# A change to a kernel

A Trainium2 kernel in raw Bass. Each change is traced through the code before it is run; then its result is given, and at the end why.

## The inputs

From the reference program:

~~~python
kernel_name = 'mk_seq_postln_d1_jaxref_r4_702da6'
_drawn_inputs = setup_inputs
def setup_inputs(seed: int=0):
    np.random.seed(seed)
    _w = jnp.asarray
    def _L0_attn_setup():
        import jax, jax.numpy as jnp
        import numpy as np
        B, T, D = (4, 512, 256)
        def ste_sign(x):
            return jax.lax.stop_gradient(jnp.sign(x) - x) + x
        key = jax.random.key(seed)
        kx, kq, kk, kv = jax.random.split(key, 4)
        return {'x': jax.random.normal(kx, (B, T, D), dtype=jnp.float32), 'bv_q': jax.random.normal(kq, (D,), dtype=jnp.float32) * 0.02, 'bv_k': jax.random.normal(kk, (D,), dtype=jnp.float32) * 0.02, 'bv_v': jax.random.normal(kv, (D,), dtype=jnp.float32) * 0.02}
    _L0_attn_in = _L0_attn_setup()
    def _L0_ffn_setup():
        import math
        import jax, jax.numpy as jnp
        import numpy as np
        CAPACITY_FACTOR = 1.25
        key = jax.random.key(seed)
        ks = jax.random.split(key, 5)
        B, S, H, F, E = (4, 1024, 256, 256, 32)
        scale_in = 1.0 / math.sqrt(H)
        scale_mid = 1.0 / math.sqrt(F)
        return {'x': jax.random.normal(ks[0], (B, S, H), dtype=jnp.float32), 'w_router': jax.random.normal(ks[1], (H, E), dtype=jnp.float32) * scale_in, 'w_gate': jax.random.normal(ks[2], (E, H, F), dtype=jnp.float32) * scale_in, 'w_up': jax.random.normal(ks[3], (E, H, F), dtype=jnp.float32) * scale_in, 'w_down': jax.random.normal(ks[4], (E, F, H), dtype=jnp.float32) * scale_mid}
    _L0_ffn_in = _L0_ffn_setup()
    _d = {'L0_attn_x': _L0_attn_in['x'], 'L0_attn_bv_q': _L0_attn_in['bv_q'], 'L0_attn_bv_k': _L0_attn_in['bv_k'], 'L0_attn_bv_v': _L0_attn_in['bv_v'], 'L0_ffn_w_router': _L0_ffn_in['w_router'], 'L0_ffn_w_gate': _L0_ffn_in['w_gate'], 'L0_ffn_w_up': _L0_ffn_in['w_up'], 'L0_ffn_w_down': _L0_ffn_in['w_down']}
    _x0 = _d['L0_attn_x']
    _d['L0_attn_x'] = jax.random.normal(jax.random.fold_in(jax.random.key(seed), 1), (4, 2048, 256), dtype=_x0.dtype)
    del _x0
    return _d
def setup_inputs(seed=0):
    import zlib
    import numpy as np
    out = dict(_drawn_inputs(seed))
    spreads = {}
    factors = {}
    for name, (base, spread) in spreads.items():
        noise = np.random.default_rng([zlib.crc32(name.encode()), seed]).standard_normal(out[name].shape)
        drawn = base * np.exp(spread * noise) if base else spread * noise
        out[name] = jnp.asarray(drawn.astype(out[name].dtype))
    for name, factor in factors.items():
        out[name] = (out[name] * factor).astype(out[name].dtype)
    return out
~~~

## The kernel

This version passes the check below. Parts that the changes do not touch are left out, as marked.

~~~python
from contextlib import ExitStack
import numpy as np
import concourse.bass as bass
from concourse import mybir
ALU = mybir.AluOpType
ACT = mybir.ActivationFunctionType
AX_X = mybir.AxisListType.X
F32 = mybir.dt.float32
F32R = mybir.dt.float32r
BF16 = mybir.dt.bfloat16
U32 = mybir.dt.uint32
P = 128
EPS = 1e-5
MASKED = -30000.0
SKIP = 65536.0
NOBODY = 1 << 20
GT = 4
GQ = GT * P
WRING = 5
SB = 4
PV = SB
SUM = {0: (4, 4), 1: (10, 13), 2: (25, 25), 3: (41, 41)}
STATS = {3: 3, 0: 7, 1: 16, 2: 26}
NORM = {3: (6, 6, 7, 7), 0: (11, 11, 12, 13), 1: (21, 22, 23, 23), 2: (29, 31, 31, 31)}
TURN = {3: 6, 0: 11, 1: 20, 2: 30}
COPY = {3: 8, 0: 16, 1: 27, 2: 33}
ROUTE = {3: 8, 0: 15, 1: 25, 2: 31}
PICK = {3: 9, 0: 19, 1: 27, 2: 34}
COUNT = {3: 9, 0: 18, 1: 27, 2: 34}
EXPS = {3: 12, 0: 20, 1: 29, 2: 38}
PLACE = {3: 12, 0: 23, 1: 31, 2: 38}
GATE = {3: (13, 16), 0: (20, 21), 1: (28, 30), 2: (38, 39)}
AHEAD = (0, 1)
SIGN = {2: 3, 3: 19, 0: 27, 1: 32}
PREP = {2: 3, 3: 16, 0: 25, 1: 34}
QUERY = {2: 6, 3: 19, 0: 30, 1: 39}
KEY = {1: (1, 4), 2: (10, 10), 3: (20, 22), 0: (37, 38)}
VHIGH = {2: 13, 3: 27, 0: 33, 1: 39}
def kernel_body(nc, x, bv_q, bv_k, bv_v, w_router, w_gate, w_up, w_down, out):
    B, T, D = x.shape
    E, _, F = w_gate.shape
    NT = B * T // P
    NG = T // GQ
    DC, FC = D // P, F // P
    N_TOK = B * T
    CAP = -(-5 * N_TOK // (4 * E))
    ROW = D + 2
    CT = -(-CAP // P)
    CFULL = CAP // P
    CREST = CAP - CFULL * P
    SLOTS = E * CAP
    ZR = 2
    assert NG == 4 and DC == 2 and FC == 2 and NT == 64 and CREST > 0 and E == 32
    STEPS = [(g, j) for g in range(NG) for j in range(GT * g + GT)]
    OFF = [0, 4, 12, 24]
    NS = len(STEPS)
    END = [OFF[g] + GT * g + GT for g in range(NG)]
    U = 4
    assert (E - 4) % U == 0
    out_rows = out.rearrange("b t d -> (b t) d")
    buf = nc.dram_tensor("expert_rows", [SLOTS, ROW], F32)
    buf_rows = buf.ap()
    with ExitStack() as ctx:
        def sb(name, shape, dt):
            return ctx.enter_context(nc.sbuf_tensor(name, shape, dt))
        def sem(name):
            return ctx.enter_context(nc.semaphore(name))
        ps = ctx.enter_context(nc.psum_tensor("ps", [P, 8, 512], F32))
# ... lines 69 to 73 left out
        iota_d = sb("iota_d", [P, GT, E], F32)
# ... lines 75 to 93 left out
        small = sb("small", [P, 8, GT], F32)
        xrow = sb("xrow", [P, 2, GT, ROW], F32)
        alone = sb("alone", [P, 2, GT, D], F32)
        x1_t = sb("x1_t", [P, DC, GQ], F32)
        top = sb("top", [P, GT], F32)
        cand = sb("cand", [P, GT, E], F32)
        topd = sb("topd", [P, GT], F32)
        hot = sb("hot", [P, 2, GT + 1, E], BF16)
        below = sb("below", [P, GT, E], F32)
        sg = sb("sg", [P, 2, GT, E], F32)
        quot = sb("quot", [P, GT, E], F32)
        pm = sb("pm", [P, GT, E], F32)
        over = sb("over", [P, GT], F32)
        rt = sb("rt", [P, 6, GT], F32)
        slot = sb("slot", [P, 2, GT], U32)
        raw = xall[:, 0:6 * U, :].rearrange("p (s k) f -> p s k f", k=6)
        w_h, w_l = (v_hl[:, n, 0:4 * 2, :].rearrange("p (s k) f -> p s k f", s=2) for n in range(2))
        r_flat = hl_ring[:, :, :, :].rearrange("p a r t -> p (a r t)")
        XN = DC * CAP
        x_h, x_l = (r_flat[:, n * 2 * XN:(n + 1) * 2 * XN].rearrange("p (s k t) -> p s k t", s=2, t=CAP)
                    for n in range(2))
        HN = FC * CAP
# ... lines 116 to 119 left out
        RO = CT * ROW
# ... lines 121 to 159 left out
        logits_done = sem("logits_done")
        route_step = sem("route_step")
        hot_ready = sem("hot_ready")
        below_ready = sem("below_ready")
        sg_ready = sem("sg_ready")
        counts_done = sem("counts_done")
        pos_read = sem("pos_read")
        seen_ready = sem("seen_ready")
        over_ready = sem("over_ready")
        gate_step = sem("gate_step")
        gate_ready = sem("gate_ready")
        slot_ready = sem("slot_ready")
        tok_step = sem("tok_step")
        alone_ready = sem("alone_ready")
# ... lines 174 to 196 left out
        def atleast(eng, s, value, settle=False):
            if isinstance(value, int) and value <= 0:
                return
            if settle and not isinstance(value, int):
                value = eng.to_reg(value)
                eng.wait_ge(consts, 10)
            eng.wait_ge(s, value)
        block = ctx.enter_context(nc.Block())
        M0, M1 = 6, 7
        RN = 8
        def x1_by_act(G, tiles):
            return G * GT + (min(tiles, GT // 2) if isinstance(G, int) and G == B * NG - 1 else tiles)
        def cols(k):
            g, j = STEPS[k]
            return g, j, max(0, j - GT * g) * P
        @block.sync
        def _(sp):
            def load_x(b, q):
                src = x[b, q * GQ:(q + 1) * GQ, :].rearrange("(i p) d -> p i d", p=P)
                sp.dma_start(xall[:, bass.ds(b * (T // P) + GT * q, GT), :], src).then_inc(x_in[q], 16)
# ... lines 217 to 228 left out
            def store_alone(G, par):
                atleast(sp, alone_ready, G + 1)
                dst = out_rows[bass.ds(G * GQ, GQ), :].rearrange("(i p) d -> p i d", p=P)
                sp.dma_start(dst, alone[:, par, :, :]).then_inc(alone_out[par], 16)
# ... lines 233 to 238 left out
            def load_raw(e, s):
                for n, w in enumerate((w_gate, w_up, w_down)):
                    sp.dma_start(raw[:, s, 2 * n:2 * n + 2, :],
                                 w[e].rearrange("(c p) f -> p c f", p=P)).then_inc(raw_in[s], 16)
            def load_xs(e, s):
                rows = buf_rows[bass.ds(e * CAP, CAP), :]
                sp.dma_start(xs[:, s, 0:CFULL, :],
                             rows[0:CFULL * P, :].rearrange("(i p) w -> p i w", p=P)).then_inc(xs_in[s], 16)
                sp.dma_start(xs[0:CREST, s, CFULL, :], rows[CFULL * P:CAP, :]).then_inc(xs_in[s], 16)
            last = (B - 1) * NG
            for s in range(U):
# ... lines 250 to 273 left out
        def _(pool):
# ... lines 275 to 299 left out
            def values_signed(b, q):
                atleast(pool, x_in[q], (b + 1) * 16, settle=True)
                atleast(pool, v_ready, b * NG + q, settle=True)
                g_.tensor_tensor(v_f32, xall[:, bass.ds(b * (T // P) + GT * q, GT), :],
                                 bv_row[:, :].unsqueeze(1).broadcast_to([P, GT, D]), ALU.mult).then_inc(vs_ready, 1)
            def values_low(b, q):
                sl = slice(GT * q, GT * q + GT)
                atleast(pool, vh_ready, b * NG + q + 1, settle=True)
                g_.tensor_tensor(v_hl[:, 1, sl, :], v_f32, v_hl[:, 0, sl, :].bitcast(F32), ALU.subtract)\
                    .then_inc(v_ready, 1)
            def rstd(G, par):
# ... lines 311 to 314 left out
                var = mv[:, :, 1]
                g_.tensor_scalar(small[:, 0, :], var, EPS, None, ALU.add).then_inc(rstd_step, 1)
                g_.tensor_tensor(small[:, 6, :], mv[:, :, 0], mone[:, :], ALU.mult).then_inc(rstd_step, 1)
                atleast(pool, rstd_step, base + 2, settle=True)
                g_.tensor_tensor(small[:, 1, :], small[:, 0, :], mhalf[:, :], ALU.pow).then_inc(rstd_step, 1)
                atleast(pool, rstd_step, base + 3, settle=True)
                g_.tensor_tensor(small[:, 7, :], small[:, 6, :], small[:, 1, :], ALU.mult).then_inc(rstd_step, 1)
                g_.tensor_tensor(small[:, 2, :], var, small[:, 1, :], ALU.mult).then_inc(rstd_step, 1)
                atleast(pool, rstd_step, base + 5, settle=True)
                g_.tensor_tensor(small[:, 3, :], small[:, 2, :], small[:, 1, :], ALU.mult).then_inc(rstd_step, 1)
                atleast(pool, rstd_step, base + 6, settle=True)
                g_.tensor_scalar(small[:, 4, :], small[:, 3, :], EPS / 4, None, ALU.add).then_inc(rstd_step, 1)
                atleast(pool, rstd_step, base + 7, settle=True)
                g_.tensor_tensor(small[:, 5, :], small[:, 4, :], mhalf[:, :], ALU.pow).then_inc(rstd_step, 1)
            def rows_alone(G, half, par):
                atleast(pool, rstd_step, G * RN + RN, settle=True)
                atleast(pool, x1_ready, x1_by_act(G, GT), settle=True)
                atleast(pool, alone_out[par], half * 16, settle=True)
                g_.tensor_tensor(alone[:, par, :, :], xrow[:, par, :, 0:D],
                                 small[:, 5, :].unsqueeze(2).broadcast_to([P, GT, D]), ALU.mult)\
                    .then_inc(alone_ready, 1)
            def token_numbers(G, par):
                g_.tensor_copy(xrow[:, par, :, D + 1].bitcast(U32), tok[:, :]).then_inc(tok_step, 1)
                atleast(pool, tok_step, G * 2 + 1, settle=True)
                g_.tensor_scalar(tok[:, :], tok[:, :], float(GQ), None, ALU.add).then_inc(tok_step, 1)
                atleast(pool, tok_step, G * 2 + 2, settle=True)
            def scatter(G, par):
                atleast(pool, gate_ready, G + 1, settle=True)
                atleast(pool, slot_ready, G + 1, settle=True)
                for i in range(GT):
                    g_.indirect_dma_start(
                        out=buf_rows, out_offset=bass.IndirectOffsetOnAxis(ap=slot[:, par, i:i + 1], axis=0),
                        in_=xrow[:, par, i, :], in_offset=None, bounds_check=SLOTS - 1,
                        oob_is_err=False).then_inc(scattered[par], 16)
# ... lines 349 to 392 left out
            def numbers(R, n):
                e, p = R * U + n, n % 2
                atleast(pool, xs_in[n % U], 32 * (R + n // U + 1), settle=True)
                if n // 2 > 1 or not isinstance(R, int) or R > 0:
                    atleast(pool, os_out[p], 16 * CT * (R * (U // 2) + n // 2 - 1), settle=True)
                for t, rows in ((slice(0, CFULL), P), (slice(CFULL, CT), CREST)):
                    g_.tensor_copy(ids[0:rows, n % U, t], xs[0:rows, n % U, t, D + 1].bitcast(U32))\
                        .then_inc(ids_half, 1)
                atleast(pool, ids_half, 2 * e + 2, settle=True)
                pool.sem_inc(ids_ready, 1)
            def second_rstd(R, n):
                e, p = R * U + n, n % 2
                atleast(pool, zmv_ready, (e + 1) * CT, settle=True)
                g_.tensor_scalar(zrs[:, p, 0, :], zmv[:, p, :, 1], EPS / 4, None, ALU.add).then_inc(zr_step, 1)
                g_.tensor_tensor(zrs[:, p, 3, :], zmv[:, p, :, 0], mone[:, 0:CT], ALU.mult).then_inc(zr_step, 1)
                atleast(pool, zr_step, 3 * e + 2, settle=True)
                g_.tensor_tensor(zrs[:, p, 1, :], zrs[:, p, 0, :], mhalf[:, 0:CT], ALU.pow)\
                    .then_inc(zr_step, 1)
                atleast(pool, zr_step, 3 * e + 3, settle=True)
                g_.tensor_tensor(zrs[:, p, 2, :], zrs[:, p, 3, :], zrs[:, p, 1, :], ALU.mult)\
                    .then_inc(zrs_ready, 1)
            def store(R, n, tiles=range(CT)):
                e, p = R * U + n, n % 2
                atleast(pool, ids_ready, e + 1, settle=True)
                for t in tiles:
                    atleast(pool, os_ready, e * CT + t + 1, settle=True)
                    rows = P if t < CFULL else CREST
                    g_.indirect_dma_start(
                        out=out_rows, out_offset=bass.IndirectOffsetOnAxis(ap=ids[0:rows, n % U, t:t + 1], axis=0),
                        in_=o_s[0:rows, p, t, :], in_offset=None, bounds_check=N_TOK - 1,
                        oob_is_err=False).then_inc(os_out[p], 16)
# ... lines 424 to 430 left out
            def turn(R, n):
                if n >= 3:
                    store(R, n - 3, range(1))
                if n >= 2:
                    second_rstd(R, n - 2)
                numbers(R, n)
                if n >= 3:
                    store(R, n - 3, range(1, CT))
# ... lines 439 to 446 left out
            RL = (E - 4) // U
# ... lines 448 to 458 left out
        def _(act):
            s_ = nc.scalar
            act.wait_ge(consts, 10)
            s_.activation(spare[:, :], spare[:, :], ACT.Sigmoid).then_inc(table_ready, 1)
            act.wait_ge(small_in, 64)
            s_.activation(bsgn[:, :, :], bvec[:, :, :], ACT.Sign).then_inc(bsgn_ready, 1)
            s_.activation(bv_row[:, :], bv_row[:, :], ACT.Sign).then_inc(bsgn_ready, 1)
            act.wait_ge(bsgn_ready, 2)
            def signs(b, q):
                act.wait_ge(x_in[q], (b + 1) * 16)
                atleast(act, sgn_turned, b * NG + q)
                s_.activation(sgn[:, :, :], xall[:, bass.ds(b * (T // P) + GT * q, GT), :], ACT.Sign)\
                    .then_inc(sgn_ready, 1)
            def values_high(b, q):
                act.wait_ge(vs_ready, b * NG + q + 1)
                atleast(act, pv_done, (b - 1) * NS + OFF[3] + GT * q + GT)
                s_.activation(v_hl[:, 0, GT * q:GT * q + GT, :], v_f32, ACT.Copy).then_inc(vh_ready, 1)
            def keys(b, q, c):
                n = b * NG + q
                act.wait_ge(qt_ready, n + 1)
                s_.activation(k_t[:, c, q * GQ:(q + 1) * GQ], q_t[:, c, q * GQ:(q + 1) * GQ], ACT.Copy,
                              scale=qk_sgn[:, c:c + 1]).then_inc(kt_ready, 1)
            def weights(b, k):
                g, j, lo = cols(k)
                n = b * NS + k
                act.wait_ge(scores_ready, n + 1)
                atleast(act, pv_done, n - WRING + 1)
                s_.activation(hl_ring[:, 0, k % WRING, lo:GQ], ps[:, k % SB, lo:GQ], ACT.Sigmoid, scale=0.25)\
                    .then_inc(ah_ready, 1)
                s_.activation(ps[:, k % SB, lo:GQ], ps[:, k % SB, lo:GQ], ACT.Sigmoid, scale=0.25)\
                    .then_inc(a_ready, 1)
            def normalise(G, turn, par, tiles=range(GT)):
                act.wait_ge(rstd_step, G * RN + 4)
                atleast(act, scattered[par], turn * 16 * GT)
                for i in tiles:
                    s_.activation(xrow[:, par, i, 0:D], res[par][:, i, :], ACT.Identity,
                                  bias=small[:, 7, i:i + 1], scale=small[:, 1, i:i + 1]).then_inc(x1_ready, 1)
            def copy_x1t(G, chunks=range(DC)):
                act.wait_ge(x1_turned, G + 1)
                atleast(act, logits_done, G)
                for c in chunks:
                    s_.activation(x1_t[:, c, :], ps[:, M0 + c, :], ACT.Copy).then_inc(x1t_ready, 1)
            def gates(G):
                act.wait_ge(below_ready, G + 1)
                atleast(act, gate_ready, G)
                s_.activation(sg[:, 0, :, :], below[:, :, :], ACT.Sigmoid).then_inc(sg_ready, 1)
                s_.activation(sg[:, 1, :, :], below[:, :, :], ACT.Sigmoid, scale=-1.0).then_inc(sg_ready, 1)
            def high_weights(R, n):
                e, s, p = R * U + n, n % U, n % 2
                act.wait_ge(raw_in[s], 48 * (R + n // U + 1))
                atleast(act, gu_done, FC * (e - 1))
                atleast(act, wl_ready, e - 1)
                s_.activation(w_h[:, p, :, :], raw[:, s, 0:4, :], ACT.Copy).then_inc(wh_ready, 1)
            def batch(b, first, last):
                for k in range(NS):
# ... lines 514 to 555 left out
            act.wait_ge(table_ready, 1)
            s_.activation(spare[:, :], spare[:, :], ACT.Silu).then_inc(table_ready, 1)
            def high_x(R, n):
                e, p = R * U + n, n % 2
                act.wait_ge(xs_turned, e + 1)
                atleast(act, gu_done, FC * (e - 1))
                atleast(act, xl_ready, e - 1)
                s_.activation(x_h[:, p, :, :], ps[:, 0:DC, 0:CAP], ACT.Copy).then_inc(xh_ready, 1)
            def silu(R, n, f):
                e = R * U + n
                act.wait_ge(gu_done, FC * e + f + 1)
                atleast(act, h_ready, FC * (e - 1) + f + 1)
                s_.activation(act_s[:, f, :], ps[:, 2 + 2 * f, 0:CAP], ACT.Silu).then_inc(silu_ready, 1)
            def second_norm(R, n):
                e, p = R * U + n, n % 2
                act.wait_ge(zrs_ready, e + 1)
                atleast(act, os_out[p], 16 * CT * (R * (U // 2) + n // 2))
                for t in range(CT):
                    rows = P if t < CFULL else CREST
                    s_.activation(o_s[0:rows, p, t, :], z[0:rows, p, t, :], ACT.Identity,
                                  bias=zrs[0:rows, p, 2, t:t + 1], scale=zrs[0:rows, p, 1, t:t + 1])\
                        .then_inc(os_ready, 1)
            def turn(R, n, ahead=True):
                if ahead and n >= 1:
                    high_weights(R, n + 1)
                silu(R, n, 0)
                if ahead:
                    high_x(R, n + 1)
                if n >= 2:
                    second_norm(R, n - 2)
                silu(R, n, 1)
# ... lines 587 to 594 left out
            RL = (E - 4) // U
# ... lines 596 to 600 left out
        def _(pe):
            mm = nc.tensor.matmul
            def keep_warm(n, bank=0, moving=q_t[:, 0, 0:GQ]):
                for _ in range(n):
                    mm(ps[:, bank, 0:moving.shape[-1]], onesb[:, :], moving, start=True, stop=True)
# ... lines 606 to 639 left out
            def turn_signs(b, q):
                n = b * NG + q
                pe.wait_ge(sgn_ready, n + 1)
                o = ps[:, M1, :].bitcast(BF16).rearrange("p (c t) -> p c t", c=DC)
                for c in range(DC):
                    for i in range(GT):
                        last = nc.tensor.transpose(o[:, c, i * P:(i + 1) * P], sgn[:, i, c * P:(c + 1) * P],
                                                   identb[:, :])
                last.then_inc(sgn_turned, 1)
            def turn_x1(G, par):
                for i in range(GT):
                    pe.wait_ge(x1_ready, G * GT + i + 1)
                    for c in range(DC):
                        last = nc.tensor.transpose(ps[:, M0 + c, i * P:(i + 1) * P],
                                                   xrow[:, par, i, c * P:(c + 1) * P], ident[:, :])
                last.then_inc(x1_turned, 1)
            def router(G):
                pe.wait_ge(x1t_ready, DC * (G + 1))
                for i in range(GT):
                    for c in range(DC):
                        last = mm(ps[:, M0, i * E:(i + 1) * E], x1_t[:, c, i * P:(i + 1) * P], w_r[:, c, :],
                                  start=(c == 0), stop=(c == DC - 1))
                last.then_inc(logits_done, 1)
            def counts(G):
                pe.wait_ge(hot_ready, G + 1)
                pe.wait_ge(seen_ready, G + 1)
                rows = hot[:, G % 2, :, :]
                for i in range(GT):
                    o = ps[:, M0, i * E:(i + 1) * E]
                    mm(o, tri[:, :], rows[:, i, :], start=True, stop=False)
                    for h in range(i):
                        mm(o, onesb[:, :], rows[:, h, :], start=False, stop=False)
                    last = mm(o, onesb[:, :], rows[:, GT, :], start=False, stop=True)
                last.then_inc(counts_done, 1)
            def batch(b, first, last):
                for k in range(NS):
# ... lines 676 to 680 left out
                    for g in (3, 0, 1, 2):
                        if g == 3 and first:
                            continue
                        G = (b - 1 if g == 3 else b) * NG + g
                        if k == TURN[g]:
                            prepared = b * NG + 2 + sum(PREP[q] < k for q in (2, 3, 0, 1))
                            if last:
                                prepared = min(prepared, B * NG)
                            atleast(pe, pos_read, G)
                            pe.wait_ge(qt_ready, prepared)
                            turn_x1(G, g % 2)
                        if k == ROUTE[g]:
# ... lines 693 to 714 left out
            G = B * NG - 1
            pe.wait_ge(al_ready, B * NS)
            keep_warm(20)
            pe.wait_ge(pos_read, G)
            for c in range(DC):
                for i in (0, 2, 1, 3):
                    if i < GT // 2:
                        pe.wait_ge(x1_ready, x1_by_act(G, i + 1))
                    else:
                        pe.wait_ge(x1_late, i + 1 - GT // 2)
                    turned = nc.tensor.transpose(ps[:, M0 + c, i * P:(i + 1) * P],
                                                 xrow[:, 1, i, c * P:(c + 1) * P], ident[:, :])
                turned.then_inc(x1_turned, 1)
# ... lines 728 to 731 left out
            def turn_x(R, n):
                e, s = R * U + n, n % U
                pe.wait_ge(xs_in[s], 32 * (R + n // U + 1))
                atleast(pe, xh_ready, e)
                atleast(pe, xl_ready, e)
                for c in range(DC):
                    for t in range(CT):
                        m = P if t < CFULL else CREST
                        last = nc.tensor.transpose(ps[:, c, t * P:t * P + m], xs[0:m, s, t, c * P:(c + 1) * P],
                                                   ident[0:m, 0:m])
                last.then_inc(xs_turned, 1)
            def gate_up(R, n, f):
                e, p = R * U + n, n % 2
                if f == 0:
                    pe.wait_ge(wl_ready, e + 1)
                    pe.wait_ge(xh_ready, e + 1)
                    pe.wait_ge(xl_ready, e + 1)
                atleast(pe, h_ready, FC * (e - 1) + f + 1)
                for u in range(2):
                    o = ps[:, 2 + 2 * f + u, 0:CAP]
                    for c in range(DC):
                        wh = w_h[:, p, 2 * u + c, f * P:(f + 1) * P]
                        wl = w_l[:, p, 2 * u + c, f * P:(f + 1) * P]
                        mm(o, wh, x_h[:, p, c, :], start=(c == 0), stop=False)
                        mm(o, wh, x_l[:, p, c, :], start=False, stop=False)
                        last = mm(o, wl, x_h[:, p, c, :], start=False, stop=(c == DC - 1))
                last.then_inc(gu_done, 1)
            def down(R, n):
                e, s, p = R * U + n, n % U, n % 2
                pe.wait_ge(h_ready, FC * (e + 1))
                pe.wait_ge(raw_in[s], 48 * (R + n // U + 1))
                atleast(pe, z_step, e * CT)
                for t in range(CT):
                    m = P if t < CFULL else CREST
                    o = ps[0:m, 6 + t // 2, (t % 2) * D:(t % 2 + 1) * D]
                    for f in range(FC):
                        last = mm(o, act_h[:, p, f, t * P:t * P + m], raw[:, s, 4 + f, :], start=(f == 0),
                                  stop=(f == FC - 1))
                    last.then_inc(y_done, 1)
            def turn(R, n, ahead=True):
                gate_up(R, n, 0)
                if ahead:
                    turn_x(R, n + 1)
                if n >= 1:
                    down(R, n - 1)
                gate_up(R, n, 1)
            pe.wait_ge(below_ready, B * NG)
            pe.wait_ge(pos_read, B * NG)
            turn_x(0, 0)
            keep_warm(8, bank=M0)
            turn(0, 0)
            turn(0, 1)
# ... lines 784 to 786 left out
            RL = (E - 4) // U
# ... lines 788 to 791 left out
        def _(dve):
            v_ = nc.vector
            dve.wait_ge(bsgn_ready, 1)
            v_.tensor_tensor(qk_sgn[:, :], bsgn[:, 0, :], bsgn[:, 1, :], ALU.mult).then_inc(qksgn_ready, 1)
            v_.memset(hot[:, 0, GT, :], 0.0).then_inc(seen_ready, 1)
            v_.memset(over[:, :], SKIP).then_inc(over_ready, 1)
            dve.wait_ge(over_ready, 1)
            dve.wait_ge(qksgn_ready, 1)
            dve.wait_ge(consts, 10)
            def queries(b, q):
                n = b * NG + q
                dve.wait_ge(sgn_turned, n + 1)
                o = ps[:, M1, :].bitcast(BF16).rearrange("p (c t) -> p c t", c=DC)
                v_.tensor_copy(q_t[:, :, q * GQ:(q + 1) * GQ], o).then_inc(qt_ready, 1)
            def low(b, k):
                g, j, lo = cols(k)
                n = b * NS + k
                r = k % WRING
                dve.wait_ge(ah_ready, n + 1)
                dve.wait_ge(a_ready, n + 1)
                atleast(dve, pv_done, n - WRING + 1)
                v_.tensor_tensor(hl_ring[:, 1, r, lo:GQ], ps[:, k % SB, lo:GQ],
                                 hl_ring[:, 0, r, lo:GQ].bitcast(F32), ALU.subtract).then_inc(al_ready, 1)
            def residual(G, i, done, par):
                dve.wait_ge(pv_done, done)
                atleast(dve, x1_ready, (G - 1) * GT)
                v_.tensor_tensor(res[par][:, i:i + 2, :], ps[:, PV + i // 2, :].rearrange("p (i d) -> p i d", d=D),
                                 xall[:, bass.ds(G * GT + i, 2), :], ALU.add).then_inc(res_ready, 2)
            def row_statistics(G, i, par):
                dve.wait_ge(res_ready, G * GT + i + 2)
                for t in (i, i + 1):
                    v_.bn_stats(stats[:, par, t, :], res[par][:, t, :]).then_inc(stats_step, 1)
            def statistics(G, par):
                row_statistics(G, GT - 2, par)
                dve.wait_ge(stats_step, (G + 1) * GT)
                atleast(dve, rstd_step, G * RN, settle=True)
                for i in range(GT):
                    v_.bn_aggr(mv[:, i, :], stats[:, par, i, :]).then_inc(mv_ready, 1)
            SN = 6
            def pick(G, part):
                base = G * SN
                if part == 0:
                    dve.wait_ge(logits_done, G + 1)
                    logits = ps[:, M0, 0:GT * E].rearrange("p (i e) -> p i e", e=E)
                    v_.tensor_reduce(top[:, :], logits, AX_X, ALU.max).then_inc(route_step, 1)
                    dve.wait_ge(route_step, base + 1)
                    atleast(dve, sg_ready, 2 * G)
                    v_.tensor_tensor(below[:, :, :], logits, top[:, :].unsqueeze(2).broadcast_to([P, GT, E]),
                                     ALU.subtract).then_inc(below_ready, 1)
                    return
                dve.wait_ge(below_ready, G + 1)
                v_.scalar_tensor_tensor(out=cand[:, :, :], in0=below[:, :, :], scalar=0.0, in1=iota_d[:, :, :],
                                        op0=ALU.is_equal, op1=ALU.mult).then_inc(route_step, 1)
                dve.wait_ge(route_step, base + 2)
                v_.tensor_reduce(topd[:, :], cand[:, :, :], AX_X, ALU.max).then_inc(route_step, 1)
                dve.wait_ge(route_step, base + 3)
                v_.tensor_tensor(hot[:, G % 2, 0:GT, :], iota_d[:, :, :],
                                 topd[:, :].unsqueeze(2).broadcast_to([P, GT, E]), ALU.is_equal)\
                    .then_inc(hot_ready, 1)
            def place(G, par):
                base = G * SN + 3
                dve.wait_ge(counts_done, G + 1)
                v_.tensor_tensor(pm[:, :, :], hot[:, G % 2, 0:GT, :],
                                 ps[:, M0, 0:GT * E].rearrange("p (i e) -> p i e", e=E), ALU.mult)\
                    .then_inc(pos_read, 1)
                with nc.allow_low_precision("whole numbers up to 64 are exact"):
                    v_.tensor_reduce(hot[:, 1 - G % 2, GT, :], hot[:, G % 2, :, :].rearrange("p i e -> p e i"), AX_X,
                                     ALU.add).then_inc(seen_ready, 1)
                dve.wait_ge(pos_read, G + 1)
                v_.tensor_reduce(rt[:, 0, :], pm[:, :, :], AX_X, ALU.add).then_inc(route_step, 1)
                dve.wait_ge(route_step, base + 1)
                v_.scalar_tensor_tensor(out=rt[:, 1, :], in0=rt[:, 0, :], scalar=CAP + 0.5, in1=over[:, :],
                                        op0=ALU.is_gt, op1=ALU.mult).then_inc(route_step, 1)
                v_.scalar_tensor_tensor(out=rt[:, 2, :], in0=topd[:, :], scalar=-float(CAP), in1=rt[:, 0, :],
                                        op0=ALU.mult, op1=ALU.add).then_inc(route_step, 1)
                dve.wait_ge(route_step, base + 3)
                v_.scalar_tensor_tensor(out=slot[:, par, :], in0=rt[:, 2, :], scalar=E * CAP - 1.0, in1=rt[:, 1, :],
                                        op0=ALU.add, op1=ALU.add).then_inc(slot_ready, 1)
            def gate(G, par, part):
                if part == 0:
                    dve.wait_ge(sg_ready, 2 * G + 2)
                    v_.reciprocal(quot[:, :, :], sg[:, 1, :, :]).then_inc(gate_step, 1)
                    dve.wait_ge(gate_step, 3 * G + 1)
                    v_.scalar_tensor_tensor(out=quot[:, :, :], in0=quot[:, :, :], scalar=2.0, in1=sg[:, 0, :, :],
                                            op0=ALU.mult, op1=ALU.mult).then_inc(gate_step, 1)
                    return
                dve.wait_ge(gate_step, 3 * G + 2)
                v_.tensor_reduce(rt[:, 3, :], quot[:, :, :], AX_X, ALU.add).then_inc(gate_step, 1)
                dve.wait_ge(gate_step, 3 * G + 3)
                v_.reciprocal(xrow[:, par, :, D], rt[:, 3, :]).then_inc(gate_ready, 1)
            def place_and_gate(G, par):
                base = G * SN + 3
                dve.wait_ge(sg_ready, 2 * G + 2)
                v_.reciprocal(quot[:, :, :], sg[:, 1, :, :]).then_inc(gate_step, 1)
                dve.wait_ge(counts_done, G + 1)
                v_.tensor_tensor(pm[:, :, :], hot[:, G % 2, 0:GT, :],
                                 ps[:, M0, 0:GT * E].rearrange("p (i e) -> p i e", e=E), ALU.mult)\
                    .then_inc(pos_read, 1)
                dve.wait_ge(gate_step, 3 * G + 1)
                v_.scalar_tensor_tensor(out=quot[:, :, :], in0=quot[:, :, :], scalar=2.0, in1=sg[:, 0, :, :],
                                        op0=ALU.mult, op1=ALU.mult).then_inc(gate_step, 1)
                dve.wait_ge(pos_read, G + 1)
                v_.tensor_reduce(rt[:, 0, :], pm[:, :, :], AX_X, ALU.add).then_inc(route_step, 1)
                dve.wait_ge(gate_step, 3 * G + 2)
                v_.tensor_reduce(rt[:, 3, :], quot[:, :, :], AX_X, ALU.add).then_inc(gate_step, 1)
                dve.wait_ge(route_step, base + 1)
                v_.scalar_tensor_tensor(out=rt[:, 1, :], in0=rt[:, 0, :], scalar=CAP + 0.5, in1=over[:, :],
                                        op0=ALU.is_gt, op1=ALU.mult).then_inc(route_step, 1)
                v_.scalar_tensor_tensor(out=rt[:, 2, :], in0=topd[:, :], scalar=-float(CAP), in1=rt[:, 0, :],
                                        op0=ALU.mult, op1=ALU.add).then_inc(route_step, 1)
                dve.wait_ge(gate_step, 3 * G + 3)
                v_.reciprocal(xrow[:, par, :, D], rt[:, 3, :]).then_inc(gate_ready, 1)
                dve.wait_ge(route_step, base + 3)
                v_.scalar_tensor_tensor(out=slot[:, par, :], in0=rt[:, 2, :], scalar=E * CAP - 1.0, in1=rt[:, 1, :],
                                        op0=ALU.add, op1=ALU.add).then_inc(slot_ready, 1)
            def low_weights(R, n):
                e, s, p = R * U + n, n % U, n % 2
                dve.wait_ge(wh_ready, e + 1)
                v_.tensor_tensor(w_l[:, p, :, :], raw[:, s, 0:4, :], w_h[:, p, :, :].bitcast(F32),
                                 ALU.subtract).then_inc(wl_ready, 1)
            def add_pair(b, g, i):
                residual(b * NG + g, i, b * NS + END[g] - GT + i + 2, g % 2)
                if i > 0:
                    row_statistics(b * NG + g, i - 2, g % 2)
            def batch(b, first, last):
                for k in range(NS):
# ... lines 918 to 924 left out
                    for g in (3, 0, 1, 2):
                        if g == 3 and first:
                            continue
                        G = (b - 1 if g == 3 else b) * NG + g
# ... lines 929 to 949 left out
            G = B * NG - 1
# ... lines 951 to 956 left out
            for i in range(GT // 2, GT):
                v_.tensor_scalar(xrow[:, 1, i, 0:D], res[1][:, i, :], mv[:, i, 0:1], small[:, 1, i:i + 1],
                                 ALU.subtract, ALU.mult).then_inc(x1_late, 1)
            dve.wait_ge(x1_turned, G + 2)
            dve.wait_ge(logits_done, G)
            v_.tensor_copy(x1_t[:, 1, :], ps[:, M0 + 1, :]).then_inc(x1t_ready, 1)
            low_weights(0, 1)
            pick(G, 0)
# ... lines 965 to 968 left out
            def low_x(R, n):
                e, p = R * U + n, n % 2
                dve.wait_ge(xh_ready, e + 1)
                atleast(dve, gu_done, FC * (e - 1))
                v_.tensor_tensor(x_l[:, p, :, :], ps[:, 0:DC, 0:CAP], x_h[:, p, :, :].bitcast(F32),
                                 ALU.subtract).then_inc(xl_ready, 1)
            def hidden(R, n, f):
                e, p = R * U + n, n % 2
                dve.wait_ge(silu_ready, FC * e + f + 1)
                atleast(dve, y_done, (e - 1) * CT)
                v_.tensor_tensor(act_h[:, p, f, :], act_s[:, f, :], ps[:, 3 + 2 * f, 0:CAP], ALU.mult)\
                    .then_inc(h_ready, 1)
            def z_statistics(e, t, rows, p):
                dve.wait_ge(z_step, e * CT + t + 1)
                v_.bn_stats(zst[0:rows, t, :], z[0:rows, p, t, :]).then_inc(zst_step, 1)
            def combine(R, n):
# ... lines 985 to 987 left out
                for t in range(CT):
                    rows = P if t < CFULL else CREST
                    dve.wait_ge(y_done, e * CT + min(CT, t // 2 * 2 + 2))
                    v_.scalar_tensor_tensor(out=z[0:rows, p, t, :],
                                            in0=ps[0:rows, 6 + t // 2, (t % 2) * D:(t % 2 + 1) * D],
                                            scalar=xs[0:rows, s, t, D:D + 1], in1=xs[0:rows, s, t, 0:D],
                                            op0=ALU.mult, op1=ALU.add).then_inc(z_step, 1)
                    if t > 0:
                        z_statistics(e, t - 1, P, p)
# ... lines 997 to 1002 left out
            def turn(R, n, ahead=True):
                hidden(R, n, 0)
                if ahead:
                    low_x(R, n + 1)
                if ahead and n >= 1:
                    low_weights(R, n + 1)
                if n >= 1:
                    combine(R, n - 1)
                hidden(R, n, 1)
# ... lines 1012 to 1017 left out
            RL = (E - 4) // U
# ... lines 1019 to 1021 left out
_INS = ["L0_attn_x", "L0_attn_bv_q", "L0_attn_bv_k", "L0_attn_bv_v", "L0_ffn_w_router", "L0_ffn_w_gate",
        "L0_ffn_w_up", "L0_ffn_w_down"]
_OUTS = [((4, 2048, 256), "float32")]
def kernel(**inputs):
# ... lines 1026 to 1031 left out
    for name in _INS:
        a = _np.ascontiguousarray(inputs[name])
        arrays[f"in_{name}_dram"] = a
        args.append(nc.dram_tensor(f"in_{name}_dram", a.shape, _mybir.dt.from_np(a.dtype), kind="ExternalInput").ap())
    for i, (shape, dtype) in enumerate(_OUTS):
        dt = _mybir.dt.from_np(_np.dtype(dtype))
        args.append(nc.dram_tensor(f"out_{i}_dram", shape, dt, kind="ExternalOutput").ap())
# ... lines 1039 to 1043 left out
~~~

## The check

Each version is built for the chip and then run in the instruction-level simulator with its race detector on. The run must end, and the outputs must be finite and agree with the reference within bounds. A version can fail by a data race, a semaphore race, a deadlock, NaN or inf, wrong values, a read of memory that it has not written, or a refusal by the build. The simulator fills memory that was never written with NaN and refuses most reads of bytes that still belong to an earlier tile. The race detector takes semaphore waits and drains, with what follows from them, as order. Queue order serves between TensorE's matmuls and transposes, except in the row-tile case below; on another engine it does not order a compute instruction's write after an earlier compute instruction's read, whatever the distance. It also counts as data races, when nothing orders them, two engines on one PSUM bank and 32-partition quadrant, reads included; two matmuls from different row tiles of one tiling mode into one bank and quadrant; and two Pool instructions in which different Q7 cores both read or both write the same 16 partitions, the cores being counted from each operand's start partition. A wait on an engine's compute instruction covers its earlier compute instructions. Most reads of SBUF or PSUM bytes last written under another tensor's name are refused, padding included.

## Change 1, to the kernel above

~~~diff
--- before.py
+++ after.py
@@ -96,15 +96,12 @@
         alone = sb("alone", [P, 2, GT, D], F32)
         x1_t = sb("x1_t", [P, DC, GQ], F32)
         top = sb("top", [P, GT], F32)
-        cand = sb("cand", [P, GT, E], F32)
         topd = sb("topd", [P, GT], F32)
         hot = sb("hot", [P, 2, GT + 1, E], BF16)
-        below = sb("below", [P, GT, E], F32)
-        sg = sb("sg", [P, 2, GT, E], F32)
+        sg_minus = sb("sg_minus", [P, GT, E], F32)
         quot = sb("quot", [P, GT, E], F32)
         pm = sb("pm", [P, GT, E], F32)
-        over = sb("over", [P, GT], F32)
-        rt = sb("rt", [P, 6, GT], F32)
+        rt = sb("rt", [P, 2, GT], F32)
         slot = sb("slot", [P, 2, GT], U32)
         raw = xall[:, 0:6 * U, :].rearrange("p (s k) f -> p s k f", k=6)
         w_h, w_l = (v_hl[:, n, 0:4 * 2, :].rearrange("p (s k) f -> p s k f", s=2) for n in range(2))
@@ -165,7 +162,6 @@
         counts_done = sem("counts_done")
         pos_read = sem("pos_read")
         seen_ready = sem("seen_ready")
-        over_ready = sem("over_ready")
         gate_step = sem("gate_step")
         gate_ready = sem("gate_ready")
         slot_ready = sem("slot_ready")
@@ -204,6 +200,11 @@
         block = ctx.enter_context(nc.Block())
         M0, M1 = 6, 7
         RN = 8
+        SN = 6
+        def by_expert(n):
+            return ps[:, M0, n * GT * E:(n + 1) * GT * E].rearrange("p (i e) -> p i e", e=E)
+        logits, pos, cand = by_expert(0), by_expert(1), by_expert(2)
+        own_pos, over = (ps[:, M0, 3 * GT * E + n * GT:3 * GT * E + (n + 1) * GT] for n in range(2))
         def x1_by_act(G, tiles):
             return G * GT + (min(tiles, GT // 2) if isinstance(G, int) and G == B * NG - 1 else tiles)
         def cols(k):
@@ -499,10 +500,10 @@
                 for c in chunks:
                     s_.activation(x1_t[:, c, :], ps[:, M0 + c, :], ACT.Copy).then_inc(x1t_ready, 1)
             def gates(G):
-                act.wait_ge(below_ready, G + 1)
+                act.wait_ge(route_step, G * SN + 2)
                 atleast(act, gate_ready, G)
-                s_.activation(sg[:, 0, :, :], below[:, :, :], ACT.Sigmoid).then_inc(sg_ready, 1)
-                s_.activation(sg[:, 1, :, :], below[:, :, :], ACT.Sigmoid, scale=-1.0).then_inc(sg_ready, 1)
+                s_.activation(sg_minus[:, :, :], logits, ACT.Sigmoid, scale=-1.0).then_inc(sg_ready, 1)
+                s_.activation(logits, logits, ACT.Sigmoid).then_inc(sg_ready, 1)
             def high_weights(R, n):
                 e, s, p = R * U + n, n % U, n % 2
                 act.wait_ge(raw_in[s], 48 * (R + n // U + 1))
@@ -665,7 +666,7 @@
                 pe.wait_ge(seen_ready, G + 1)
                 rows = hot[:, G % 2, :, :]
                 for i in range(GT):
-                    o = ps[:, M0, i * E:(i + 1) * E]
+                    o = pos[:, i, :]
                     mm(o, tri[:, :], rows[:, i, :], start=True, stop=False)
                     for h in range(i):
                         mm(o, onesb[:, :], rows[:, h, :], start=False, stop=False)
@@ -686,7 +687,8 @@
                             prepared = b * NG + 2 + sum(PREP[q] < k for q in (2, 3, 0, 1))
                             if last:
                                 prepared = min(prepared, B * NG)
-                            atleast(pe, pos_read, G)
+                            atleast(pe, slot_ready, G)
+                            atleast(pe, gate_step, 3 * G - 1)
                             pe.wait_ge(qt_ready, prepared)
                             turn_x1(G, g % 2)
                         if k == ROUTE[g]:
@@ -715,7 +717,8 @@
             G = B * NG - 1
             pe.wait_ge(al_ready, B * NS)
             keep_warm(20)
-            pe.wait_ge(pos_read, G)
+            pe.wait_ge(slot_ready, G)
+            pe.wait_ge(gate_step, 3 * G - 1)
             for c in range(DC):
                 for i in (0, 2, 1, 3):
                     if i < GT // 2:
@@ -775,8 +778,7 @@
                 if n >= 1:
                     down(R, n - 1)
                 gate_up(R, n, 1)
-            pe.wait_ge(below_ready, B * NG)
-            pe.wait_ge(pos_read, B * NG)
+            pe.wait_ge(slot_ready, B * NG)
             turn_x(0, 0)
             keep_warm(8, bank=M0)
             turn(0, 0)
@@ -794,8 +796,6 @@
             dve.wait_ge(bsgn_ready, 1)
             v_.tensor_tensor(qk_sgn[:, :], bsgn[:, 0, :], bsgn[:, 1, :], ALU.mult).then_inc(qksgn_ready, 1)
             v_.memset(hot[:, 0, GT, :], 0.0).then_inc(seen_ready, 1)
-            v_.memset(over[:, :], SKIP).then_inc(over_ready, 1)
-            dve.wait_ge(over_ready, 1)
             dve.wait_ge(qksgn_ready, 1)
             dve.wait_ge(consts, 10)
             def queries(b, q):
@@ -827,82 +827,73 @@
                 atleast(dve, rstd_step, G * RN, settle=True)
                 for i in range(GT):
                     v_.bn_aggr(mv[:, i, :], stats[:, par, i, :]).then_inc(mv_ready, 1)
-            SN = 6
             def pick(G, part):
                 base = G * SN
                 if part == 0:
                     dve.wait_ge(logits_done, G + 1)
-                    logits = ps[:, M0, 0:GT * E].rearrange("p (i e) -> p i e", e=E)
                     v_.tensor_reduce(top[:, :], logits, AX_X, ALU.max).then_inc(route_step, 1)
                     dve.wait_ge(route_step, base + 1)
-                    atleast(dve, sg_ready, 2 * G)
-                    v_.tensor_tensor(below[:, :, :], logits, top[:, :].unsqueeze(2).broadcast_to([P, GT, E]),
+                    v_.tensor_tensor(logits, logits, top[:, :].unsqueeze(2).broadcast_to([P, GT, E]),
                                      ALU.subtract).then_inc(below_ready, 1)
                     return
                 dve.wait_ge(below_ready, G + 1)
-                v_.scalar_tensor_tensor(out=cand[:, :, :], in0=below[:, :, :], scalar=0.0, in1=iota_d[:, :, :],
+                v_.scalar_tensor_tensor(out=cand, in0=logits, scalar=0.0, in1=iota_d[:, :, :],
                                         op0=ALU.is_equal, op1=ALU.mult).then_inc(route_step, 1)
                 dve.wait_ge(route_step, base + 2)
-                v_.tensor_reduce(topd[:, :], cand[:, :, :], AX_X, ALU.max).then_inc(route_step, 1)
+                v_.tensor_reduce(topd[:, :], cand, AX_X, ALU.max).then_inc(route_step, 1)
                 dve.wait_ge(route_step, base + 3)
-                v_.tensor_tensor(hot[:, G % 2, 0:GT, :], iota_d[:, :, :],
+                v_.tensor_tensor(hot[:, G % 2, 0:GT, :], cand,
                                  topd[:, :].unsqueeze(2).broadcast_to([P, GT, E]), ALU.is_equal)\
                     .then_inc(hot_ready, 1)
             def place(G, par):
                 base = G * SN + 3
                 dve.wait_ge(counts_done, G + 1)
-                v_.tensor_tensor(pm[:, :, :], hot[:, G % 2, 0:GT, :],
-                                 ps[:, M0, 0:GT * E].rearrange("p (i e) -> p i e", e=E), ALU.mult)\
-                    .then_inc(pos_read, 1)
+                v_.tensor_tensor(pm[:, :, :], hot[:, G % 2, 0:GT, :], pos, ALU.mult).then_inc(pos_read, 1)
                 with nc.allow_low_precision("whole numbers up to 64 are exact"):
                     v_.tensor_reduce(hot[:, 1 - G % 2, GT, :], hot[:, G % 2, :, :].rearrange("p i e -> p e i"), AX_X,
                                      ALU.add).then_inc(seen_ready, 1)
                 dve.wait_ge(pos_read, G + 1)
-                v_.tensor_reduce(rt[:, 0, :], pm[:, :, :], AX_X, ALU.add).then_inc(route_step, 1)
+                v_.tensor_reduce(own_pos, pm[:, :, :], AX_X, ALU.add).then_inc(route_step, 1)
                 dve.wait_ge(route_step, base + 1)
-                v_.scalar_tensor_tensor(out=rt[:, 1, :], in0=rt[:, 0, :], scalar=CAP + 0.5, in1=over[:, :],
-                                        op0=ALU.is_gt, op1=ALU.mult).then_inc(route_step, 1)
-                v_.scalar_tensor_tensor(out=rt[:, 2, :], in0=topd[:, :], scalar=-float(CAP), in1=rt[:, 0, :],
+                v_.tensor_scalar(over, own_pos, CAP + 0.5, SKIP, ALU.is_gt, ALU.mult).then_inc(route_step, 1)
+                v_.scalar_tensor_tensor(out=rt[:, 0, :], in0=topd[:, :], scalar=-float(CAP), in1=own_pos,
                                         op0=ALU.mult, op1=ALU.add).then_inc(route_step, 1)
                 dve.wait_ge(route_step, base + 3)
-                v_.scalar_tensor_tensor(out=slot[:, par, :], in0=rt[:, 2, :], scalar=E * CAP - 1.0, in1=rt[:, 1, :],
+                v_.scalar_tensor_tensor(out=slot[:, par, :], in0=rt[:, 0, :], scalar=E * CAP - 1.0, in1=over,
                                         op0=ALU.add, op1=ALU.add).then_inc(slot_ready, 1)
             def gate(G, par, part):
                 if part == 0:
                     dve.wait_ge(sg_ready, 2 * G + 2)
-                    v_.reciprocal(quot[:, :, :], sg[:, 1, :, :]).then_inc(gate_step, 1)
+                    v_.reciprocal(quot[:, :, :], sg_minus[:, :, :]).then_inc(gate_step, 1)
                     dve.wait_ge(gate_step, 3 * G + 1)
-                    v_.scalar_tensor_tensor(out=quot[:, :, :], in0=quot[:, :, :], scalar=2.0, in1=sg[:, 0, :, :],
+                    v_.scalar_tensor_tensor(out=quot[:, :, :], in0=quot[:, :, :], scalar=2.0, in1=logits,
                                             op0=ALU.mult, op1=ALU.mult).then_inc(gate_step, 1)
                     return
                 dve.wait_ge(gate_step, 3 * G + 2)
-                v_.tensor_reduce(rt[:, 3, :], quot[:, :, :], AX_X, ALU.add).then_inc(gate_step, 1)
+                v_.tensor_reduce(rt[:, 1, :], quot[:, :, :], AX_X, ALU.add).then_inc(gate_step, 1)
                 dve.wait_ge(gate_step, 3 * G + 3)
-                v_.reciprocal(xrow[:, par, :, D], rt[:, 3, :]).then_inc(gate_ready, 1)
+                v_.reciprocal(xrow[:, par, :, D], rt[:, 1, :]).then_inc(gate_ready, 1)
             def place_and_gate(G, par):
                 base = G * SN + 3
                 dve.wait_ge(sg_ready, 2 * G + 2)
-                v_.reciprocal(quot[:, :, :], sg[:, 1, :, :]).then_inc(gate_step, 1)
+                v_.reciprocal(quot[:, :, :], sg_minus[:, :, :]).then_inc(gate_step, 1)
                 dve.wait_ge(counts_done, G + 1)
-                v_.tensor_tensor(pm[:, :, :], hot[:, G % 2, 0:GT, :],
-                                 ps[:, M0, 0:GT * E].rearrange("p (i e) -> p i e", e=E), ALU.mult)\
-                    .then_inc(pos_read, 1)
+                v_.tensor_tensor(pm[:, :, :], hot[:, G % 2, 0:GT, :], pos, ALU.mult).then_inc(pos_read, 1)
                 dve.wait_ge(gate_step, 3 * G + 1)
-                v_.scalar_tensor_tensor(out=quot[:, :, :], in0=quot[:, :, :], scalar=2.0, in1=sg[:, 0, :, :],
+                v_.scalar_tensor_tensor(out=quot[:, :, :], in0=quot[:, :, :], scalar=2.0, in1=logits,
                                         op0=ALU.mult, op1=ALU.mult).then_inc(gate_step, 1)
                 dve.wait_ge(pos_read, G + 1)
-                v_.tensor_reduce(rt[:, 0, :], pm[:, :, :], AX_X, ALU.add).then_inc(route_step, 1)
+                v_.tensor_reduce(own_pos, pm[:, :, :], AX_X, ALU.add).then_inc(route_step, 1)
                 dve.wait_ge(gate_step, 3 * G + 2)
-                v_.tensor_reduce(rt[:, 3, :], quot[:, :, :], AX_X, ALU.add).then_inc(gate_step, 1)
+                v_.tensor_reduce(rt[:, 1, :], quot[:, :, :], AX_X, ALU.add).then_inc(gate_step, 1)
                 dve.wait_ge(route_step, base + 1)
-                v_.scalar_tensor_tensor(out=rt[:, 1, :], in0=rt[:, 0, :], scalar=CAP + 0.5, in1=over[:, :],
-                                        op0=ALU.is_gt, op1=ALU.mult).then_inc(route_step, 1)
-                v_.scalar_tensor_tensor(out=rt[:, 2, :], in0=topd[:, :], scalar=-float(CAP), in1=rt[:, 0, :],
+                v_.tensor_scalar(over, own_pos, CAP + 0.5, SKIP, ALU.is_gt, ALU.mult).then_inc(route_step, 1)
+                v_.scalar_tensor_tensor(out=rt[:, 0, :], in0=topd[:, :], scalar=-float(CAP), in1=own_pos,
                                         op0=ALU.mult, op1=ALU.add).then_inc(route_step, 1)
                 dve.wait_ge(gate_step, 3 * G + 3)
-                v_.reciprocal(xrow[:, par, :, D], rt[:, 3, :]).then_inc(gate_ready, 1)
+                v_.reciprocal(xrow[:, par, :, D], rt[:, 1, :]).then_inc(gate_ready, 1)
                 dve.wait_ge(route_step, base + 3)
-                v_.scalar_tensor_tensor(out=slot[:, par, :], in0=rt[:, 2, :], scalar=E * CAP - 1.0, in1=rt[:, 1, :],
+                v_.scalar_tensor_tensor(out=slot[:, par, :], in0=rt[:, 0, :], scalar=E * CAP - 1.0, in1=over,
                                         op0=ALU.add, op1=ALU.add).then_inc(slot_ready, 1)
             def low_weights(R, n):
                 e, s, p = R * U + n, n % U, n % 2
~~~

### Trace

**Step 1, the diff in order.**
- Allocations: `cand`, `below`, `sg` and `over` leave SBUF. `sg_minus` [P,4,32] is new, and `rt` shrinks from 6 rows to 2.
- Semaphore `over_ready` goes, with its memset and its wait.
- New views of `ps[:, M0, ...]` (bank 6): `logits` columns 0–127, `pos` 128–255, `cand` 256–383, `own_pos` 384–387, `over` 388–391. `SN = 6` moves up to the shared scope.
- `gates` (ScalarE): the wait changes from `below_ready` to `route_step, G * SN + 2`. It reads `logits` from bank 6 twice and writes it once.
- `counts` (TensorE): the output moves to `pos`.
- `turn_x1` guards: `pos_read` becomes `slot_ready, G` plus `gate_step, 3 * G - 1`, in the loop and in the tail. The expert start waits on `slot_ready, B * NG`.
- VectorE `pick`, `place`, `gate`, `place_and_gate`: operands move to bank 6, `hot` compares `cand` with `topd`, and `over` comes from `tensor_scalar`.

**Step 2, space and operand legality.** SBUF shrinks. The last bank column used is 391, below 512 fp32. Does any VectorE instruction take two PSUM tensors? `in0=logits, in1=iota_d` has one; `cand` with `topd` has one; `hot` with `pos` has one; `in0=topd, in1=own_pos` has one; `in0=rt[:, 0, :], in1=over` has one; `quot` with `logits` has one. All the new PSUM writes are fp32, a 4-byte dtype as the Trainium skill's "PSUM — Partial Sum Buffer" page requires of VectorE and ScalarE. `tensor_scalar(over, own_pos, CAP + 0.5, SKIP, ...)` uses two immediates. No refusal is seen.

**Step 3, values.** `counts` uses `start=True` in a bank holding live `logits`. That clears written-bits of the bank, not data, and the four groups for i = 0..3 run one after another, so each accumulates correctly. Each finished group's data remains.

Does `hot` keep its meaning? `cand` holds `iota_d` at a maximum and 0 elsewhere. Slot is `topd * -CAP + own_pos + E*CAP - 1`, so the passing arithmetic places expert e at `iota_d = E - e`, at least 1. Then `cand == topd` marks one expert. `over` is 65536 or 0, as before. With `rt` rows renumbered, row 0 is written before the slot reads it (`base + 3`) and row 1 before its reciprocal (`3 * G + 3`). Values hold if accesses are ordered.

**Step 4, the removed waits.** `atleast(dve, sg_ready, 2 * G)` guarded `below` against ScalarE's reads for G-1. `logits` is now rewritten by the router only after `turn_x1(G)`, which waits `gate_step` 3G-1, the second `gate_step` increment of G-1. For G = 1 that is 2: `reciprocal` gives 1, the product with `logits` gives 2. That product followed `sg_ready` 2(G-1)+2, so both sigmoids are done. `sg_minus` is rewritten behind `gate_ready, G`. Reuse across groups closes.

**Step 5, can the heavier `turn_x1` guard deadlock?** TURN[0] = 11 on TensorE now needs group 3's gate part 0 at GATE 13 on VectorE; formerly it needed PLACE 12. TURN[1] = 20 already needed `pos_read` from PLACE[0] = 23, three steps ahead, so TensorE's issue of scores leads by about that much. 13 against 11 is two steps, inside that lead. The exact issue lines of `batch` and `scores` are left out, so this is only likely to hold; no cycle appears in printed lines.

**Step 6, bank 6 between ScalarE and VectorE.** Question: after `gates` is released, does VectorE still touch bank 6? For G = 0, `gates` waits `route_step` 2. The increment to 2 is on the write of `cand`. VectorE then waits for the same value and issues
`v_.tensor_reduce(topd[:, :], cand, AX_X, ALU.max)`, a read of bank 6, and after `route_step` 3 the `hot` comparison, another read of bank 6. ScalarE, released by the same 2, issues `s_.activation(sg_minus[:, :, :], logits, ...)`, a read of bank 6, and then a write of `logits` there.

All of these cover partitions 0–127, so all four quadrants. The bytes differ (columns 0–127 against 256–383), but the PSUM page says that two engines on one bank and quadrant collide whatever the address, reads included. In `gates` there is no wait on `hot_ready` or `route_step` 3; in `pick` part 1 there is no wait on `sg_ready`. Formerly ScalarE read SBUF `below` and VectorE SBUF `cand`, so the overlap was harmless.

**Step 7, does some longer chain order the two?** In the loop, EXPS[0] = 20 for ScalarE and PICK[0] = 19, COUNT[0] = 18. A chain through TensorE would be: `counts` waits `hot_ready`, later scores follow, and `weights` waits `scores_ready`. But the lead found in step 5 (TensorE at step 20 waits for VectorE at 23) puts scores for step 20 ahead of `counts` at step 18. Scores for step 20 then do not imply `hot_ready`. The call sites are left out.

In the tail for G = 15 there are no more scores at all: TensorE has already passed `al_ready, B * NS`. VectorE does `pick(G, 0)`; the rest of the sequence is left out. `gates(15)` waits `route_step` 92 = 15*6+2, and the `topd` reduce waits 92 as well. No printed chain separates them.

**Step 8, bank 6 between ScalarE and TensorE.** `counts(G)` waits only `hot_ready, G + 1` and `seen_ready, G + 1`, then writes `pos` in bank 6. `gates(G)` does not feed either semaphore: `hot` comes from `cand` and `topd` alone. So the matmuls can write bank 6 while ScalarE is reading and writing `logits`. Formerly `gates` was off the bank entirely. This is a second unordered pair, TensorE write against ScalarE access.

**Step 9, bank 6 in `place`.** `place` waits `counts_done` and `pos_read`, not `sg_ready`, and reads `pos`, writes `own_pos` and `over`. With PLACE[3] = 12 and EXPS[3] = 12, the sigmoids may overlap it. Whether a later `a_ready` orders it depends on left-out lines. `place_and_gate` does wait `sg_ready` 2G+2 first, so the tail's placement is safe against ScalarE.

**Step 10, weighing.** Byte dependencies, values, operand rules and reuse across groups all close. The bank-level order does not: steps 6 and 8 give ScalarE beside VectorE, and ScalarE beside TensorE, on bank 6 in the same quadrants, released by the same `route_step` value. The first meeting is expected in the first group's routing or, failing that, in the last group's tail. An unseen wait in `batch` could only cover the loop sites. The forecast is a data race of the PSUM bank kind.

Verdict before the run: it fails with a data race (chance of passing: 6 in 100).

### Result

The version failed with a data race.

~~~text
PsumBankConflict: PSUM bank conflict (core 0): Activation READ(ps) and the earlier DVE READ(ps) both use PSUM bank 6, partitions 0-31, and nothing orders them: the earlier instruction is DVE instruction #52 and engine Activation is only synchronized with DVE instructions through #51.
Prior Instruction I-6782 : DVE TensorReduce wait:S[route_step]>=2 out=[dt.float32@topd_set:[[4, 128], [1, 4]]] in=[dt.float32@ps_set+3328:[[4096, 128], [32, 4], [1, 32]]] op=AluOpType.max axis=AxisListType.X  update:S[route_step]++1
Current Instruction I-1523 : ACT Activation wait:S[route_step]>=2 out=[dt.float32@sg_minus_set:[[128, 128], [1, 128]]] in=[dt.float32@ps_set+3072:[[4096, 128], [1, 128]], 0, -1, 0] func=ActivationFunctionType.Sigmoid  update:S[sg_ready]++1
~~~

## Trying a fix

Step 6: DVE's `topd` reduce, I-6782, and ScalarE's first sigmoid, I-1523, share `route_step` 2 and bank 6. The repair runs `gates` after `counts_done` (step 8) and `place` after `sg_ready` (step 9). ScalarE's `logits` write also needs a wait on its earlier read.

~~~diff
--- before.py
+++ after.py
@@ -501,7 +501,8 @@
                     s_.activation(x1_t[:, c, :], ps[:, M0 + c, :], ACT.Copy).then_inc(x1t_ready, 1)
             def gates(G):
-                act.wait_ge(route_step, G * SN + 2)
+                act.wait_ge(counts_done, G + 1)
                 atleast(act, gate_ready, G)
                 s_.activation(sg_minus[:, :, :], logits, ACT.Sigmoid, scale=-1.0).then_inc(sg_ready, 1)
+                act.wait_ge(sg_ready, 2 * G + 1)
                 s_.activation(logits, logits, ACT.Sigmoid).then_inc(sg_ready, 1)
             def high_weights(R, n):
@@ -847,4 +848,5 @@
                     .then_inc(hot_ready, 1)
             def place(G, par):
+                dve.wait_ge(sg_ready, 2 * G + 2)
                 base = G * SN + 3
                 dve.wait_ge(counts_done, G + 1)
~~~

`counts_done` follows `hot_ready`, so DVE's `cand` reads and the matmuls precede both sigmoids; `gate`, `place` and `place_and_gate` then follow `sg_ready`. The middle wait orders ScalarE's write after its own read. The new risk is deadlock, but every `EXPS` step follows its `COUNT` step, and no `PLACE` step precedes its `EXPS` step. Likely safe; the call order inside a step and the tail are left out. Chance of passing: 84 in 100.

The patched version passed the check.

The run confirms that the three waits suffice together; none was tested alone, and it was not run on a chip. The patch cures the fault and keeps the routing scratch in bank 6. It gives up the overlap of the sigmoids with the `hot` comparison and the matmuls of `counts`. The forecast's doubt about deadlock is gone for this check, though its call order inside a step was a guess at left-out lines.

## Why change 1 failed

The rule that decides the case stands in the check and on the Trainium skill's PSUM page: two engines on one bank and quadrant conflict, reads and different bytes included.

Before the change `gates` read `below` and wrote `sg`, both in SBUF, and `cand` was there too, so the shared release did no harm.

A chip would be harmed where the accesses overlap, which a common release makes likely. The page measured ScalarE reads against VectorE reads raising `PSUM_COLLISION`, mostly with wrong data.

The trace in hindsight. Step 6 decided it and named the very pair. Two clauses of step 10 are false. It has both pairs released by the same `route_step` value, while `hot_ready` and `seen_ready` release the matmuls of `counts`, as step 8 says. It also has the byte dependencies close, while `gates` writes `logits` after ScalarE's own read of them with no wait between, and the check takes no queue order there. Recounted: column 391 as the last of the new views, 3G-1 = 2 for G = 1, and 15*6+2 = 92 all hold.

Steps 5, 7 and 9 lean on left-out call sites of `batch`. For step 7 the result settles the first group: no wait there orders the pair. Step 5's heavier `turn_x1` guard is still in the patched version, which passed, so it does not deadlock there.

The fault of step 8, the possible one of step 9, which left-out lines would settle, and ScalarE's write after its read were reported by no run. The patched version orders all of them, and the tail's pair as well.

To carry over. When a change moves an engine's operands from SBUF into a PSUM bank that another engine still uses, check every later access to that bank and quadrant after the releasing increment, not only the bytes shared. A wait on the producer's increment does not cover that producer's next read of the bank.
